# A change to a kernel

A Trainium2 kernel in raw Bass. Each change is traced through the code before it is run; then its result is given, and at the end why.

## The inputs

From the reference program:

~~~python
kernel_name = 'mk_early_fusion_d1_tok_img256_r4_6adcf0'
~~~

The reference program's inputs, by name, type and shape:

~~~text
x: float32 [128, 3, 128, 128]
txt: float32 [128, 32, 64]
L0_tok_ln_p1_g: float32 [3072]
L0_tok_ln_p1_b: float32 [3072]
L0_tok_W_patch: float32 [3072, 64]
L0_tok_b_patch: float32 [64]
L0_tok_ln_p2_g: float32 [64]
L0_tok_ln_p2_b: float32 [64]
L0_tok_cls: float32 [1, 1, 64]
L0_tok_pos: float32 [1, 17, 64]
L0_tok_attn_ln_g: float32 [4, 64]
L0_tok_attn_ln_b: float32 [4, 64]
L0_tok_Wqkv: float32 [4, 64, 768]
L0_tok_Wo: float32 [4, 256, 64]
L0_tok_bo: float32 [4, 64]
L0_tok_ff_ln_g: float32 [4, 64]
L0_tok_ff_ln_b: float32 [4, 64]
L0_tok_W1: float32 [4, 64, 128]
L0_tok_b1: float32 [4, 128]
L0_tok_W2: float32 [4, 128, 64]
L0_tok_b2: float32 [4, 64]
L0_tok_ln_f_g: float32 [64]
L0_tok_ln_f_b: float32 [64]
L0_ffn_W_gat: float32 [64, 16]
L0_ffn_att_src: float32 [4, 4]
L0_ffn_att_dst: float32 [4, 4]
L0_ffn_b_gat: float32 [16]
L0_ffn_ln_gamma: float32 [16]
L0_ffn_ln_beta: float32 [16]
L0_ffn_W1: float32 [4, 64, 128]
L0_ffn_b1: float32 [4, 128]
L0_ffn_W2: float32 [4, 128, 64]
L0_ffn_b2: float32 [4, 64]
L0_ffn_edge_index: int32 [2, 262144]
~~~

## The kernel

This version passes the check below. Parts that the changes do not touch are left out, as marked.

~~~python
from contextlib import ExitStack
import concourse.bass as bass
from concourse import mybir
F32 = mybir.dt.float32
I32 = mybir.dt.int32
U32 = mybir.dt.uint32
BF16 = mybir.dt.bfloat16
ALU = mybir.AluOpType
ACT = mybir.ActivationFunctionType
AX = mybir.AxisListType
B = 128
IMG = 128
PATCH = 32
GRID = IMG // PATCH
CH = 3
PD = CH * PATCH * PATCH
D = 64
NV = GRID * GRID + 1
NTXT = 32
NF = NV + NTXT
LAYERS = 4
HEADS = 4
DH = 64
MLP = 128
EXPERTS = 4
GH = 4
GF = GH * EXPERTS
NODES = B * NF
EDGES = 262144
EPS = 1e-5
MASK = 32768.0
class Chain:
    def __init__(self, eng, sem, per_round, round_no, before=0):
        self.eng, self.sem, self.per_round, self.round_no, self.n = eng, sem, per_round, round_no, 0
        self.before = before
    def step(self, ins):
        ins.then_inc(self.sem, 1)
        self.n += 1
    def settle(self):
        self.eng.wait_ge(self.sem, self.round_no * self.per_round + (self.before + self.n))
    def close(self):
        assert self.n == self.per_round, self.n
def wait_apart(eng, sem, value, passed):
    eng.wait_ge(sem, value)
    eng.sem_inc(passed, 1)
def spread(ap, at, count):
    shape = list(ap.shape)
    shape.insert(at, count)
    return ap.unsqueeze(at).to_broadcast(shape)
# ... lines 50 to 56 left out
    def sb(name, shape, dt=F32):
        return ctx.enter_context(nc.sbuf_tensor(name, shape, dt))
    def ps(name, shape, dt=F32):
        return ctx.enter_context(nc.psum_tensor(name, shape, dt))
    def sem(name):
        sems.append(nc.alloc_semaphore(name))
        return sems[-1]
# ... lines 64 to 66 left out
    for mask, scale in ((left, 1.0), (right, MASK)):
        reps = mask.shape[1]
        pattern = [[0, reps], [1, images * tokens]]
# ... lines 70 to 83 left out
def identity(pool, done, n, ident):
    pool.memset(ident, 0.0).then_inc(done, 1)
    pool.wait_ge(done, n + 1)
    pool.affine_select(out=ident, in_=ident, compare_op=ALU.not_equal, fill=1.0, base=0,
                       pattern=[[-1, ident.shape[1]]], channel_multiplier=1).then_inc(done, 1)
    return n + 2
COLS = EDGES // 128
# ... lines 91 to 93 left out
def edge_rounds(eng, count, body, first=0, rounds=COLS // 8, together=1):
    with eng.Fori(0, 4) as i:
        at = first + i * (rounds // 4)
# ... lines 97 to 101 left out
def embed_and_sort(nc, x, ln1_g, ln1_b, W, b_patch, ln2_g, ln2_b, cls, pos, tokens, edge_index, keys_sorted,
                   count_i, last_counts):
    GI = 16
# ... lines 105 to 108 left out
    WN = D + 2
    PT = NG * GP // 128
    PREP = 4
    EPI = 12
    JC = 8
    NC = PATCH // JC
    HB = 8
# ... lines 116 to 121 left out
    two = range(2)
    with ExitStack() as ctx:
        sb, ps, sem = tools(nc, ctx)
# ... lines 125 to 134 left out
        ones = sb("ones_e", [128, 128])
        ident = sb("ident_e", [WN, WN])
        col_sum = sb("col_sum", [128, D])
        const = sb("const", [128, D])
        rows = sb("rows_e", [128, 3, D])
# ... lines 140 to 142 left out
        stat = sb("stat_e", [128, 4, PT])
        half = sb("half_e", [128, PT])
        accT = sb("accT", [WN, NG * GP])
        y = sb("y_e", [128, PT, D])
        y2 = sb("y2_e", [128, PT, D])
# ... lines 148 to 158 left out
        iota_b = sb("iota_pb", [128, 128, HB], BF16)
# ... lines 160 to 162 left out
        zeros = sb("zeros_p", [128, 128], BF16)
# ... lines 164 to 173 left out
        ident_set = sem("e_ident_set")
# ... lines 175 to 185 left out
        var_ready = sem("e_var_ready")
        rstd_ready = sem("e_rstd_ready")
        chain_sem = sem("e_chain")
        y_ready = sem("e_y_ready")
        out_ready = sem("e_out_ready")
        stored = sem("e_stored")
        edges_in = sem("p_edges_in")
        iota_ready = sem("p_iota")
# ... lines 194 to 200 left out
        hot_ready = [sem(f"p_hot_ready{s}") for s in two]
# ... lines 202 to 499 left out
def run_vit(nc, tokens, ln_g, ln_b, Wqkv, Wo, bo, ff_g, ff_b, W1, b1, W2, b2, f_g, f_b, txt, fused):
    T = VT
    TILES, CT, CHUNKS = VTILES, VCT, VCHUNKS
# ... lines 503 to 513 left out
    with ExitStack() as ctx:
        sb, ps, sem = tools(nc, ctx)
        X = sb("X", [T, TILES, D])
# ... lines 517 to 533 left out
        rows = sb("rows_v", [T, 2, D])
        ident = sb("ident_v", [T, T])
# ... lines 536 to 539 left out
        half = sb("half_v", [T, CT])
# ... lines 541 to 544 left out
        stat = [sb(f"stat_v{n}", [T, 3, CT]) for n in range(2)]
# ... lines 546 to 550 left out
        peak = [sb(f"peak_v{n}", [T, HEADS]) for n in range(3)]
# ... lines 552 to 573 left out
        var_ready = sem("v_var")
        rstd_ready = sem("v_rstd")
# ... lines 576 to 596 left out
        chain = sem("v_chain")
        out_ready = sem("v_out_ready")
        stored = sem("v_stored")
# ... lines 600 to 839 left out
        def _(dve):
# ... lines 841 to 853 left out
            def spread_biases(l):
                small = (psT, psU)[l % 2]
# ... lines 856 to 888 left out
            def statistics(n, c):
                x = X[:, tiles(c), :]
                m = vit_size(c)
                total = stat[n % 2][:, 0, 0:m]
# ... lines 893 to 901 left out
            def normalised(n, kind, l, c, j):
                m = vit_size(c)
                dve.wait_ge(rstd_ready, n)
                rstd = spread(stat[n % 2][:, 2, 0:m], 2, D)
# ... lines 906 to 916 left out
                else:
                    to = xf[:, tiles(c), :]
# ... lines 919 to 923 left out
            for g in slots:
# ... lines 925 to 960 left out
                for n, kind, l, c, j in here:
# ... lines 962 to 968 stand in the diff
    N = CT * T
    CHUNKS = B // IPT // CT
    EH = 2 * D
# ... lines 972 to 977 stand in the diff
        sb, ps, sem = tools(nc, ctx)
        H = sb("H", [T, CHUNKS * CT, D])
        wg = sb("wg", [D, GH, EXPERTS])
# ... lines 981 to 986 left out
        bias = sb("bias_f", [T, EXPERTS * D])
        mask_left = sb("mask_left_f", [128, T], BF16)
        mask_right = sb("mask_right_f", [128, N], BF16)
        ident = sb("ident_f", [T, T])
        maskL = sb("maskL_f", [128, 1, T])
        maskR = sb("maskR_f", [128, CT, T])
        half = sb("half_f", [T, CT])
        peak = sb("peak_f", [T, 1])
# ... lines 995 to 1008 left out
        rows = [sb(f"rows_f{n}", [T, CT, ROW]) for n in two]
        eo = [sb(f"eo_f{n}", [T, CT, EXPERTS * D]) for n in two]
# ... lines 1011 to 1024 left out
        loaded = sem("f_loaded")
        consts = sem("f_consts")
# ... lines 1027 to 1032 stand in the diff
        var_ready = sem("f_var")
        rstd_ready = sem("f_rstd")
# ... lines 1035 to 1066 left out
        def _(sync):
# ... lines 1068 to 1081 left out
            for g in slots:
# ... lines 1083 to 1085 left out
                for c in chunk(g, 4):
                    sync.wait_ge(eo_out, 2 * c + 2)
                    sync.dma_start(by_tile(expert_out)[:, tiles(c), :], eo[c % 2][:]).then_inc(eo_stored[c % 2], 16)
                for c in chunk(g, 3):
                    sync.wait_ge(rows_out, c + 1)
                    sync.dma_start(by_tile(src_table)[:, tiles(c), :], rows[c % 2][:]).then_inc(rows_stored[c % 2], 16)
# ... lines 1092 to 1096 left out
        def _(pool):
            n = block_masks(pool, consts, IPT, NF, maskL[:], maskR[:])
            n = identity(pool, consts, n, ident[:])
            for to in xh1:
                pool.memset(to[:, :, D:D + 1], 1.0).then_inc(consts, 1)
            pool.memset(peak[:], PEAK).then_inc(consts, 1)
            pool.memset(half[:], -0.5).then_inc(consts, 1)
            pool.wait_ge(consts, n + 4)
# ... lines 1105 to 1110 stand in the diff
                    for c in chunk(g, lag):
                        k += 1
                        pool.wait_ge(var_ready, k)
                        pool.tensor_tensor(stat[:, 2, :], stat[:, 1, :], half[:], ALU.pow).then_inc(rstd_ready, 1)
                if g == 1:
                    pool.wait_ge(ends_ready, 2)
                    pool.partition_all_reduce(ends[:, 1, :, :].rearrange("p n r -> p (n r)"),
                                              ends[:, 0, :, :].rearrange("p n r -> p (n r)"), 128,
                                              bass.bass_isa.ReduceOp.max).then_inc(ends_all, 1)
# ... lines 1120 to 1221 left out
        def _(dve):
            a_chain, b_chain, d_chain = Steps(dve, chain_a), Steps(dve, chain_b), Steps(dve, chain_d)
# ... lines 1224 to 1239 left out
            by_head = wg_ext[:, 0:TF].rearrange("k (h f) -> k h f", f=HF)
# ... lines 1241 to 1245 left out
            dve.reduce_sum(wg_ext[0:D, TF:ROW].rearrange("k (n h) -> k n h", n=2), w_att[:], AX.X).then_inc(w_ready, 1)
            def decode_tokens():
# ... lines 1248 to 1252 left out
                dve.reduce_max(ends[:, 0, 0, :], empty[:].rearrange(per_round, r=ROUNDS), AX.X).then_inc(ends_ready, 1)
                dve.wait_ge(ends_ready, 1)
# ... lines 1255 to 1260 stand in the diff
                d_chain.settle()
                d_chain.step(dve.tensor_copy(start_i[:, 0:ROUNDS], start_f[:]))
                d_chain.step(dve.tensor_scalar(place_f[:], start_f[:], float(REACH), None, ALU.is_ge))
# ... lines 1264 to 1284 left out
            for g in slots:
                first, second = chunk(g, 0), chunk(g, 2)
# ... lines 1287 to 1332 left out
                for c in second:
# ... lines 1334 to 1336 left out
                    dve.tensor_scalar(stat2[:, 1, :], stat2[:, 0, :], 1.0 / D, EPS, ALU.mult, ALU.add)\
                        .then_inc(var_ready, 1)
                for c in chunk(g, 4):
                    expert_rows(c, 0)
                for c in second:
                    dve.wait_ge(rstd_ready, k2)
# ... lines 1343 to 1354 left out
                if g == 0:
                    decode_tokens()
# ... lines 1357 to 1369 stand in the diff
        src_rows = sb("src_rows", [128, NF, ROW])
        raw_bound = sb("raw_bound", [128, NF, GH])
        bound = sb("bound", [128, NF, GH])
# ... lines 1373 to 1387 stand in the diff
        from_dst = sb("from_dst", [128, RB, GH])
        ex = sb("ex_r", [128, RB, GH])
        hot_b = [sb(f"hot_b{n}", [128, 128, RB], BF16) for n in two]
# ... lines 1391 to 1393 left out
        picked = sb("picked", [128, RB * NF * GH])
        spread_val = [sb(f"spread_val{s}", [128, HB * NF * TF]) for s in two]
        psum = ps("psum_r", [128, 8 * 512])
# ... lines 1397 to 1409 stand in the diff
        chain = sem("r_chain")
        hot_ready = sem("r_hot_ready")
        turned = sem("r_turned")
        turned_out = sem("r_turned_out")
        cast = sem("r_cast")
        dst_ready = sem("r_dst_ready")
        dst_taken = sem("r_dst_taken")
# ... lines 1417 to 1421 left out
        sums_read = sem("r_sums_read")
        passed = sem("r_passed")
        act_passed = sem("r_act_passed")
        pe_passed = sem("r_pe_passed")
        dve_passed = sem("r_dve_passed")
        block = ctx.enter_context(nc.Block())
        def columns(r):
            return bass.ds(r * RB, RB)
# ... lines 1430 to 1442 left out
        def start_of(eng, r):
            return eng.value_load(start_i[0:1, bass.ds(r, 1)], min_val=0, max_val=NF - WIN)
# ... lines 1445 to 1448 left out
        def both_paths(eng, path):
            wide = eng.value_load(wide_i[0:1, 0:1], min_val=0, max_val=1)
            with eng.If(wide < 1):
                path(False)
            with eng.If(wide > 0):
                path(True)
        @block.sync
# ... lines 1456 to 1461 stand in the diff
            def next_nodes(n, r):
                pool.tensor_copy(node[n][:], source[:, columns(r)]).then_inc(copied, 1)
            def gather(n):
                for k in range(RB):
                    pool.indirect_dma_start(
                        gathered[n][:, k, :], None, src_table,
                        bass.IndirectOffsetOnAxis(ap=node[n][:, k:k + 1].bitcast(U32), axis=0))\
# ... lines 1469 to 1482 stand in the diff
                    pool.wait_ge(src_taken, r + 1)
                    pool.sem_inc(passed, 1)
                    pool.wait_ge(copied, r + 2)
                    pool.sem_inc(passed, 1)
                    gather(1 - n)
# ... lines 1488 to 1496 stand in the diff
            def widen(n):
                act.activation(hot_f[n][:], hot_b[n][:].rearrange("p i k -> p k i"), ACT.Copy).then_inc(cast, 1)
            def exps():
                act.activation(ex[:], logit[:, 2, :, :], ACT.Exp).then_inc(exp_ready, 1)
            def path(wide):
                act.wait_ge(turned, 1)
# ... lines 1503 to 1508 stand in the diff
                act.wait_ge(logit_ready, 1)
                exps()
                def pair(at):
                    for n in two:
                        r = at + n
                        act.wait_ge(src_in[n], 16 * RB * (at // 2 + 1))
                        act.activation(node[n][:], source[:, columns(r + 2)], ACT.Copy).then_inc(copied, 1)
                        for s in two:
                            wait_apart(act, batch_used[s], r + 1, act_passed)
                        act.wait_ge(hot_ready, r + 2)
                        widen(1 - n)
# ... lines 1520 to 1524 left out
                edge_pairs(act, count, pair)
# ... lines 1526 to 1539 stand in the diff
                    last.then_inc(turned, 1)
                def target_rows(start):
                    for k in range(RB):
                        for n in range(PARTS):
                            rows = dst_parts[:, n, :] if wide else dst_parts[:, n, bass.ds(start * GH, WIN * GH)]
                            last = pe.matmul(dst_psum(wide, k), hot_T[:, k * 128:(k + 1) * 128], rows,
                                             start=(n == 0), stop=(n == PARTS - 1), skip_group_check=True)
                    last.then_inc(dst_ready, 1)
                def add_up(s, n, place):
                    for k in range(HB):
                        base = k * width * TF
                        hot = hot_f[n][:, s * HB + k, :]
                        if wide:
                            for b, size in sums:
                                at = base + b * HALF * TF
                                last = pe.matmul(psum[:, b * 512:b * 512 + size], hot, spread_val[s][:, at:at + size],
                                                 start=False, stop=False, skip_group_check=True)
                        else:
                            last = pe.matmul(psum[:, bass.ds(place, WIN * TF)], hot,
# ... lines 1559 to 1574 stand in the diff
                        place = None if wide else place_of(pe, r)
                        after = None if wide else start_of(pe, r + 2)
                        wait_apart(pe, turned_out, r + 2, pe_passed)
                        pe.wait_ge(hot_ready, r + 3)
                        targets(n)
                        wait_apart(pe, cast, r + 1, pe_passed)
                        pe.wait_ge(batch_ready[0], r + 2)
                        add_up(0, n, place)
                        wait_apart(pe, dst_taken, r + 2, pe_passed)
                        pe.wait_ge(turned_out, r + 3)
                        target_rows(after)
                        pe.wait_ge(batch_ready[1], r + 2)
# ... lines 1587 to 1593 stand in the diff
        @block.vector
        def _(dve):
            ch = Steps(dve, prep)
# ... lines 1597 to 1614 stand in the diff
                    left = rest[:]
            for s in two:
# ... lines 1617 to 1651 stand in the diff
                    tokens = iota_f[:, 0:NF] if wide else iota_f[:, bass.ds(start, WIN)]
                    picks = picked[:, 0:RB * width * GH].rearrange("p (k t h) -> p k t h", k=RB, h=GH)
                    ch.step(dve.tensor_tensor(hots(n, wide), spread(tok[:, columns(r)], 2, width),
                                              spread(tokens, 1, RB), ALU.is_equal))
                    ch.settle()
                    dve.sem_inc(dve_passed, 1)
# ... lines 1658 to 1667 left out
                    last.then_inc(dst_taken, 1)
                    dve.wait_ge(dst_taken, r + 1)
                    ch.step(dve.reduce_sum(from_dst[:], picks.rearrange("p k t h -> p k h t"), AX.X))
                    dve.wait_ge(src_in[n], landed)
                    dve.sem_inc(dve_passed, 1)
# ... lines 1673 to 1679 left out
                    dve.tensor_tensor(logit[:, 2, :, :], logit[:, 0, :, :], logit[:, 1, :, :],
                                      ALU.subtract).then_inc(logit_ready, 1)
# ... lines 1682 to 1686 left out
                def spread_values(s, n):
                    at = slice(s * HB, (s + 1) * HB)
                    dve.tensor_tensor(spread_val[s][:, 0:HB * width * TF]
# ... lines 1690 to 1697 stand in the diff
                    for n in two:
                        r = at + n
                        dve.wait_ge(turned, r + 1)
                        dve.sem_inc(dve_passed, 1)
                        dve.wait_ge(cast, r + 1)
                        one_hot(n, r + 2)
                        for s in two:
                            dve.wait_ge(batch_ready[s], r + 1)
                            dve.sem_inc(dve_passed, 1)
                        logits(1 - n, r + 1, 16 * RB * (at // 2 + (1 + n)))
                        for s in two:
                            if s == 0:
                                dve.wait_ge(src_taken, r + 2)
                                dve.sem_inc(dve_passed, 1)
                            dve.wait_ge(batch_used[s], r + 1)
                            spread_values(s, n)
# ... lines 1714 to 1759 stand in the diff
        out_parts = sem("m_out_parts")
# ... lines 1761 to 1836 stand in the diff
    def step(self, ins):
        ins.then_inc(self.sem, 1)
        self.n += 1
    def settle(self):
        self.eng.wait_ge(self.sem, self.n)
RB = 8
ROUNDS = COLS // RB
PAD = 3
HF = EXPERTS + 1
TF = GH * HF
ROW = TF + 2 * GH
WIN = 16
BANK = 512 // TF
REACH = BANK - WIN + 1
BANKS = -(-(NF - WIN + 1) // REACH)
# ... lines 1852 to 1868 left out
def vit_chunks(slot, at, layers=range(LAYERS)):
# ... lines 1870 to 1882 left out
        at = i * (COLS // 16)
        with eng.If(at * 8 < count):
            edge_rounds(eng, count, body, at, COLS // 16, 2)
def early_fusion(nc, x, txt, ln1_g, ln1_b, W_patch, b_patch, ln2_g, ln2_b, cls, pos, attn_g, attn_b, Wqkv, Wo, bo,
# ... lines 1887 to 1892 left out
    hidden = scratch("hidden", (NODES, D))
    expert_out = scratch("expert_out", (NODES, EXPERTS * D))
    src_table = scratch("src_table", (NODES, ROW))
    with ExitStack() as ctx:
        sb, _, _ = tools(nc, ctx)
        keys_sorted = sb("keys_sorted", [128, COLS])
        count_i = sb("count_i", [128, 2], I32)
        last_counts = sb("last_counts", [128, NF])
        embed_and_sort(nc, x, ln1_g, ln1_b, W_patch, b_patch, ln2_g, ln2_b, cls, pos, tokens, edge_index,
                       keys_sorted, count_i, last_counts)
        agg = sb("agg", [128, NF, GF + GH])
        run_vit(nc, tokens, attn_g, attn_b, Wqkv, Wo, bo, ff_g, ff_b, W1, b1, W2, b2, f_g, f_b, txt, fused)
# ... lines 1905 to 1914 stand in the diff
        'L0_tok_W1', 'L0_tok_b1', 'L0_tok_W2', 'L0_tok_b2', 'L0_tok_ln_f_g', 'L0_tok_ln_f_b',
# ... lines 1916 to 1936 left out
~~~

## The check

Each version is built for the chip and then run in the instruction-level simulator with its race detector on. The run must end, and the outputs must be finite and agree with the reference within bounds. A version can fail by a data race, a semaphore race, a deadlock, NaN or inf, wrong values, a read of memory that it has not written, or a refusal by the build. The simulator fills memory that was never written with NaN and refuses most reads of bytes that still belong to an earlier tile.

## Change 1, to the kernel above

~~~diff
--- before.py
+++ after.py
@@ -962,7 +962,7 @@
                     normalised(n, kind, l, c, j)
             ch.settle()
 def fuse_and_expert(nc, fused, gat_w, att_src, att_dst, W1, b1, W2, b2, hidden, src_table, expert_out, keys_sorted,
-                    edges):
+                    edges, fixed):
     IPT = 2
     T = IPT * NF
     CT = 4
@@ -972,6 +972,7 @@
     PEAK = -float(D)
     LOADS = ((0, 1), (1, 2), (2, 6), (6, CHUNKS))
     source, img, tok, start_i, place_i, wide_i = edges
+    iota_f, iota_b, ident_r, ident_b, zeros = fixed
     slots = range(CHUNKS + 5)
     two = range(2)
     with ExitStack() as ctx:
@@ -1027,6 +1028,7 @@
         masks_ready = sem("f_masks_ready")
         ones_set = sem("f_ones_set")
         w_ready = sem("f_w_ready")
+        fixed_set = sem("f_fixed_set")
         chain_a = sem("f_chain_a")
         chain_b = sem("f_chain_b")
         chain_d = sem("f_chain_d")
@@ -1105,6 +1107,9 @@
             for i, to in enumerate(hT2):
                 pool.memset(to[D:D + 1, :], 1.0).then_inc(consts, 1)
                 pool.wait_ge(consts, n + 5 + i)
+            pool.iota(iota_f[:], pattern=[[1, 128]], base=0, channel_multiplier=0,
+                      allow_small_or_imprecise_dtypes=True).then_inc(fixed_set, 1)
+            identity(pool, fixed_set, 1, ident_r[:])
             k = 0
             for g in slots:
                 for stat, lag in ((stat1, 0), (stat2, 2)):
@@ -1255,6 +1260,10 @@
                 d_chain.step(dve.tensor_scalar(empty[:], tok[:, 0:COLS], -1.0, None, ALU.mult))
                 d_chain.settle()
                 dve.reduce_max(ends[:, 0, 1, :], empty[:].rearrange(per_round, r=ROUNDS), AX.X).then_inc(ends_ready, 1)
+                dve.wait_ge(fixed_set, 3)
+                dve.memset(zeros[:], 0.0)
+                dve.tensor_copy(iota_b[:], spread(iota_f[:], 2, RB))
+                d_chain.step(dve.tensor_copy(ident_b[:], ident_r[:]))
             def decode_places():
                 dve.wait_ge(ends_all, 1)
                 d_chain.step(dve.tensor_scalar(start_f[:], ends[:, 1, 1, :], -1.0, float(NF - WIN), ALU.mult, ALU.min))
@@ -1357,13 +1366,14 @@
                 if g == 2:
                     decode_places()
             d_chain.settle()
-def route_edges(nc, count_i, last_counts, src_table, edges, agg):
+def route_edges(nc, count_i, last_counts, src_table, edges, fixed, agg, mix_loads):
     HB = RB // 2
     HALF = (NF + 1) // 2
     SLOPE = 0.2
     PARTS = 3
     CHAIN = 4
     source, img, tok, start_i, place_i, wide_i = edges
+    iota_f, iota_b, ident_f, ident, zeros = fixed
     two = range(2)
     with ExitStack() as ctx:
         sb, ps, sem = tools(nc, ctx)
@@ -1373,15 +1383,12 @@
         rest = sb("rest", [128, NF, GH])
         dst_parts = sb("dst_parts", [128, PARTS, NF * GH], BF16)
         top = sb("top", [128, 2, GH])
+        top_all = sb("top_all", [GH, 1])
+        top_diag = sb("top_diag", [GH, GH])
+        ones = sb("ones_r", [GH, 128])
         last_row = sb("last_row", [128, ROW])
         z = sb("z_r", [128, 2, NF, GH])
-        dense = sb("dense", [128, NF, TF])
         from_last = sb("from_last", [128, NF, TF])
-        zeros = sb("zeros_r", [128, 512])
-        iota_f = sb("iota_r", [128, 128])
-        iota_b = sb("iota_rb", [128, 128, RB], BF16)
-        ident_f = sb("ident_rf", [128, 128])
-        ident = sb("ident_r", [128, 128], BF16)
         node = [sb(f"node_{n}", [128, RB], I32) for n in two]
         gathered = [sb(f"gathered{n}", [128, RB, ROW]) for n in two]
         logit = sb("logit", [128, 3, RB, GH])
@@ -1397,13 +1404,15 @@
         nodes_in = sem("r_nodes_in")
         prep = sem("r_prep")
         top_ready = sem("r_top_ready")
-        top_all = sem("r_top_all")
+        top_turned = sem("r_top_turned")
+        diag_ready = sem("r_diag")
+        top_spread = sem("r_top_spread")
+        top_here = sem("r_top_here")
+        mix_in = sem("r_mix_in")
         last_in = sem("r_last_in")
         dense_logit = sem("r_dense_logit")
         dense_exp = sem("r_dense_exp")
-        iota_ready = sem("r_iota")
-        ident_set = sem("r_ident")
-        decoded = sem("r_decoded")
+        parts_ready = sem("r_parts_ready")
         copied = sem("r_copied")
         src_in = [sem(f"r_src_in{n}") for n in two]
         src_taken = sem("r_src_taken")
@@ -1456,6 +1465,9 @@
         def _(sync):
             sync.dma_start(src_rows[:], src_table.rearrange("(b t) f -> b t f", t=NF)).then_inc(nodes_in, 16)
             sync.dma_start(last_row[:], src_table[NODES - 1].partition_broadcast(128)).then_inc(last_in, 16)
+            for to, source_rows in mix_loads:
+                sync.dma_start(to, source_rows).then_inc(mix_in, 16)
+            sync.wait_ge(mix_in, 16 * len(mix_loads))
         @block.gpsimd
         def _(pool):
             count = pool.value_load(count_i[0:1, 0:1], min_val=0, max_val=COLS)
@@ -1469,14 +1481,8 @@
                         .then_inc(src_in[n], 16)
             for n in two:
                 next_nodes(n, n)
-            pool.iota(iota_f[:], pattern=[[1, 128]], base=0, channel_multiplier=0,
-                      allow_small_or_imprecise_dtypes=True).then_inc(iota_ready, 1)
-            identity(pool, ident_set, 0, ident_f[:])
             pool.wait_ge(copied, 1)
             gather(0)
-            pool.wait_ge(top_ready, 1)
-            pool.partition_all_reduce(top[:, 1, :], top[:, 0, :], 128, bass.bass_isa.ReduceOp.max)\
-                .then_inc(top_all, 1)
             def pair(at):
                 for n in two:
                     r = at + n
@@ -1488,9 +1494,6 @@
             edge_pairs(pool, count, pair)
         @block.scalar
         def _(act):
-            act.wait_ge(dense_logit, 1)
-            act.activation(z[:], z[:], ACT.Exp).then_inc(dense_exp, 1)
-            act.wait_ge(decoded, 1)
             count = act.value_load(count_i[0:1, 0:1], min_val=0, max_val=COLS)
             def out_of_psum(wide):
                 act.activation(hot_T[:], turned_psum(wide), ACT.Copy).then_inc(turned_out, 1)
@@ -1503,6 +1506,8 @@
                 out_of_psum(wide)
                 act.wait_ge(hot_ready, 1)
                 widen(0)
+                act.wait_ge(dense_logit, 1)
+                act.activation(z[:], z[:], ACT.Exp).then_inc(dense_exp, 1)
                 wait_apart(act, dst_ready, 1, act_passed)
                 act.wait_ge(turned, 2)
                 out_of_psum(wide)
@@ -1526,14 +1531,15 @@
             both_paths(act, path)
         @block.tensor
         def _(pe):
-            pe.wait_ge(decoded, 1)
+            small = psum[:, 6 * 512:7 * 512]
+            pe.wait_ge(top_ready, 2)
+            pe.transpose(small[0:GH, 0:128], top[:, 0, :], ident_f[:]).then_inc(top_turned, 1)
+            pe.wait_ge(diag_ready, 1)
+            pe.matmul(small[:, 128:128 + GH], ones[:], top_diag[:], start=True, stop=True).then_inc(top_spread, 1)
             count = pe.value_load(count_i[0:1, 0:1], min_val=0, max_val=COLS)
             def path(wide):
                 sums = [(0, HALF * TF), (1, (NF - HALF) * TF)] if wide else [(n, BANK * TF) for n in range(BANKS)]
                 width = NF if wide else WIN
-                for n, size in sums:
-                    pe.matmul(psum[:, n * 512:n * 512 + size], zeros[:, 0:128], zeros[:, 0:size],
-                              start=True, stop=False, skip_group_check=True)
                 def targets(n):
                     for k in range(RB):
                         last = pe.transpose(turned_psum(wide)[:, k * 128:(k + 1) * 128], hot_b[n][:, :, k], ident[:])
@@ -1559,16 +1565,22 @@
                                              spread_val[s][:, base:base + WIN * TF],
                                              start=False, stop=False, skip_group_check=True)
                     last.then_inc(batch_used[s], 1)
-                for n in two:
-                    start = None if wide else start_of(pe, n)
-                    if n:
-                        wait_apart(pe, turned_out, n, pe_passed)
-                    pe.wait_ge(hot_ready, n + 1)
-                    targets(n)
-                    if n:
-                        wait_apart(pe, dst_taken, n, pe_passed)
-                    pe.wait_ge(turned_out, n + 1)
-                    target_rows(start)
+                first = [None if wide else start_of(pe, n) for n in two]
+                if wide:
+                    pe.wait_ge(top_here, 1)
+                pe.wait_ge(hot_ready, 1)
+                targets(0)
+                wait_apart(pe, parts_ready, 1, pe_passed)
+                pe.wait_ge(turned_out, 1)
+                target_rows(first[0])
+                pe.wait_ge(hot_ready, 2)
+                targets(1)
+                for n, size in sums:
+                    pe.matmul(psum[:, n * 512:n * 512 + size], zeros[:, 0:128], zeros[:, 0:size],
+                              start=True, stop=False, skip_group_check=True)
+                wait_apart(pe, dst_taken, 1, pe_passed)
+                pe.wait_ge(turned_out, 2)
+                target_rows(first[1])
                 def pair(at):
                     for n in two:
                         r = at + n
@@ -1587,7 +1599,7 @@
                         add_up(1, n, place)
                 edge_pairs(pe, count, pair)
                 for n, size in sums:
-                    last = pe.matmul(psum[:, n * 512:n * 512 + size], zeros[:, 0:128], zeros[:, 0:size],
+                    last = pe.matmul(psum[:, n * 512:n * 512 + 1], zeros[:, 0:128], zeros[:, 0:1],
                                      start=False, stop=True, skip_group_check=True)
                 last.then_inc(sums_ready, 1)
             both_paths(pe, path)
@@ -1597,18 +1609,25 @@
             by_head = lambda t: t.rearrange("p t (h f) -> p t h f", f=HF)
             a_src, a_dst = src_rows[:, :, TF:TF + GH], src_rows[:, :, TF + GH:ROW]
             rows = by_head(src_rows[:, :, 0:TF])
-            ch.step(dve.memset(zeros[:], 0.0))
-            dve.wait_ge(iota_ready, 1)
-            ch.step(dve.tensor_copy(iota_b[:], spread(iota_f[:], 2, RB)))
+            def one_hot(n, r):
+                dve.tensor_tensor(hot_b[n][:], spread(img[:, columns(r)], 1, 128), iota_b[:], ALU.is_equal)\
+                    .then_inc(hot_ready, 1)
+            for n in two:
+                one_hot(n, n)
+            dve.memset(ones[:], 1.0).then_inc(top_ready, 1)
             dve.wait_ge(nodes_in, 16)
             dve.reduce_max(top[:, 0, :], a_src.rearrange("p t h -> p h t"), AX.X).then_inc(top_ready, 1)
-            dve.wait_ge(ident_set, 2)
-            ch.step(dve.tensor_copy(ident[:], ident_f[:]))
             left = a_dst
             for n in range(PARTS):
                 part = dst_parts[:, n, :].rearrange("p (t h) -> p t h", h=GH)
                 ch.step(dve.tensor_copy(part, left))
                 ch.settle()
+                if n == 0:
+                    dve.wait_ge(top_turned, 1)
+                    ch.step(dve.reduce_max(top_all[:], psum[0:GH, 6 * 512:6 * 512 + 128], AX.X))
+                if n == 1:
+                    dve.tensor_scalar(top_diag[:], ident_f[0:GH, 0:GH], top_all[:, 0:1], None, ALU.mult)\
+                        .then_inc(diag_ready, 1)
                 if n < PARTS - 1:
                     ch.step(dve.tensor_tensor(rest[:], left, part, ALU.subtract))
                     ch.settle()
@@ -1617,35 +1636,34 @@
                 dve.sem_inc(batch_used[s], 1)
                 dve.sem_inc(batch_ready[s], 1)
             dve.sem_inc(src_taken, 1)
-            dve.sem_inc(decoded, 1)
-            dve.wait_ge(top_all, 1)
+            dve.sem_inc(parts_ready, 1)
             ch.step(dve.tensor_tensor(z[:, 0, :, :], a_src, a_dst, ALU.add))
-            ch.step(dve.tensor_tensor(raw_bound[:], a_dst, spread(top[:, 1, :], 1, NF), ALU.add))
-            ch.settle()
-            ch.step(dve.scalar_tensor_tensor(bound[:], raw_bound[:], SLOPE, raw_bound[:], ALU.mult, ALU.max))
             dve.wait_ge(last_in, 16)
             ch.step(dve.tensor_tensor(z[:, 1, :, :], a_dst, spread(last_row[:, TF:TF + GH], 1, NF), ALU.add))
+            dve.wait_ge(top_spread, 1)
+            dve.tensor_copy(top[:, 1, :], psum[:, 6 * 512 + 128:6 * 512 + 128 + GH]).then_inc(top_here, 1)
             ch.settle()
             z_flat = z[:].rearrange("p n t h -> p (n t h)")
             ch.step(dve.scalar_tensor_tensor(z_flat, z_flat, SLOPE, z_flat, ALU.mult, ALU.max))
+            dve.wait_ge(top_here, 1)
+            ch.step(dve.tensor_tensor(raw_bound[:], a_dst, spread(top[:, 1, :], 1, NF), ALU.add))
+            ch.settle()
+            ch.step(dve.scalar_tensor_tensor(bound[:], raw_bound[:], SLOPE, raw_bound[:], ALU.mult, ALU.max))
             ch.settle()
             dve.tensor_tensor(z[:], z[:], spread(bound[:], 1, 2), ALU.subtract).then_inc(dense_logit, 1)
             dve.wait_ge(dense_exp, 1)
             ch.step(dve.tensor_tensor(z[:, 1, :, :], z[:, 1, :, :], spread(last_counts[:], 2, GH), ALU.mult))
-            ch.settle()
-            ch.step(dve.tensor_tensor(by_head(dense[:]), rows, spread(z[:, 0, :, :], 3, HF), ALU.mult))
+            ch.step(dve.tensor_tensor(by_head(agg[:]), rows, spread(z[:, 0, :, :], 3, HF), ALU.mult))
+            ch.settle()
             ch.step(dve.tensor_tensor(by_head(from_last[:]), spread(z[:, 1, :, :], 3, HF),
                                       spread(last_row[:, 0:TF].rearrange("p (h f) -> p h f", f=HF), 1, NF),
                                       ALU.mult))
             ch.settle()
-            ch.step(dve.tensor_tensor(dense[:], dense[:], from_last[:], ALU.add))
+            ch.step(dve.tensor_tensor(agg[:], agg[:], from_last[:], ALU.add))
             ch.settle()
             count = dve.value_load(count_i[0:1, 0:1], min_val=0, max_val=COLS)
             def path(wide):
                 width = NF if wide else WIN
-                def one_hot(n, r):
-                    dve.tensor_tensor(hot_b[n][:], spread(img[:, columns(r)], 1, 128), iota_b[:], ALU.is_equal)\
-                        .then_inc(hot_ready, 1)
                 def logits(n, r, landed):
                     ch = Chain(dve, chain, CHAIN, r)
                     start = None if wide else start_of(dve, r)
@@ -1690,8 +1708,6 @@
                                       .rearrange("p (k t f) -> p k t f", k=HB, f=TF),
                                       spread(hots(n, wide)[:, at, :], 3, TF), spread(val(n)[:, at, :], 2, width),
                                       ALU.mult).then_inc(batch_ready[s], 1)
-                for n in two:
-                    one_hot(n, n)
                 logits(0, 0, 16 * RB)
                 values(0, 0)
                 def pair(at):
@@ -1714,46 +1730,34 @@
                         values(1 - n, r + 1)
                 edge_pairs(dve, count, pair)
                 dve.wait_ge(sums_ready, 1)
-                if wide:
-                    for n, at in enumerate((slice(0, HALF), slice(HALF, NF))):
-                        size = (at.stop - at.start) * TF
-                        dve.tensor_tensor(agg[:, at, :],
-                                          psum[:, n * 512:n * 512 + size].rearrange("p (t f) -> p t f", f=TF),
-                                          dense[:, at, :], ALU.add).then_inc(sums_read, 1)
-                    dve.wait_ge(sums_read, 2)
-                else:
-                    dve.tensor_copy(agg[:], dense[:]).then_inc(sums_read, 1)
-                    for n in range(BANKS):
-                        at = slice(n * REACH, min(n * REACH + BANK, NF))
-                        size = (at.stop - at.start) * TF
-                        dve.wait_ge(sums_read, n + 1)
-                        dve.tensor_tensor(agg[:, at, :], agg[:, at, :],
-                                          psum[:, n * 512:n * 512 + size].rearrange("p (t f) -> p t f", f=TF),
-                                          ALU.add).then_inc(sums_read, 1)
-                    dve.wait_ge(sums_read, BANKS + 1)
+                places = (slice(0, HALF), slice(HALF, NF)) if wide else \
+                    [slice(n * REACH, min(n * REACH + BANK, NF)) for n in range(BANKS)]
+                for n, at in enumerate(places):
+                    size = (at.stop - at.start) * TF
+                    if n:
+                        dve.wait_ge(sums_read, n)
+                    dve.tensor_tensor(agg[:, at, :], agg[:, at, :],
+                                      psum[:, n * 512:n * 512 + size].rearrange("p (t f) -> p t f", f=TF),
+                                      ALU.add).then_inc(sums_read, 1)
+                dve.wait_ge(sums_read, len(places))
             both_paths(dve, path)
-def mix_experts(nc, agg, hidden, expert_out, b_gat, gamma, beta, out):
+def mix_experts(nc, agg, hid, eo, affine, out):
     with ExitStack() as ctx:
         sb, ps, sem = tools(nc, ctx)
-        hid = sb("hid", [128, NF, D])
-        eo = sb("eo_m", [128, NF, EXPERTS * D])
         part = [sb(f"part{n}", [128, NF, D]) for n in range(2)]
-        rows = sb("rows_m", [128, 3, GF])
         den = sb("den", [128, NF, GH])
         y = sb("y_m", [128, NF, GF])
         y2 = sb("y2_m", [128, NF, GF])
         stat = sb("stat_m", [128, 4, NF])
-        half = sb("half_m", [128, NF])
+        beta_sum = sb("beta_sum", [128, EXPERTS])
         score = sb("score", [128, NF, EXPERTS])
         rank = sb("rank", [128, NF, EXPERTS])
-        better = sb("better", [128, NF])
+        better = sb("better", [128, NF, EXPERTS])
         gate = sb("gate", [128, NF, EXPERTS])
-        rows_in = sem("m_rows_in")
-        hid_in = sem("m_hid_in")
-        eo_in = sem("m_eo_in")
-        half_set = sem("m_half_set")
+        eps = sb("eps_m", [128, 1])
+        rank_set = sem("m_rank_set")
         var_ready = sem("m_var")
-        rstd_ready = sem("m_rstd")
+        dev_ready = sem("m_dev")
         shifted = sem("m_shifted")
         exped = sem("m_exped")
         chain = sem("m_chain")
@@ -1761,76 +1765,78 @@
         out_ready = sem("m_out_ready")
         stored = sem("m_stored")
         block = ctx.enter_context(nc.Block())
-        by_node = lambda t: t.rearrange("(b t) f -> b t f", t=NF)
+        PIECES = ((0, 25), (25, NF))
         @block.sync
         def _(sync):
-            for n, row in enumerate((b_gat, gamma, beta)):
-                sync.dma_start(rows[:, n, :], row.partition_broadcast(128)).then_inc(rows_in, 16)
-            sync.dma_start(hid[:], by_node(hidden)).then_inc(hid_in, 16)
-            sync.dma_start(eo[:], by_node(expert_out)).then_inc(eo_in, 16)
-            sync.wait_ge(out_ready, 1)
-            sync.dma_start(out, hid[:]).then_inc(stored, 16)
-            sync.wait_ge(stored, 16)
+            for n, (first, end) in enumerate(PIECES):
+                sync.wait_ge(out_ready, n + 1)
+                sync.dma_start(out[:, first:end, :], hid[:, first:end, :]).then_inc(stored, 16)
+            sync.wait_ge(stored, 16 * len(PIECES))
         @block.gpsimd
         def _(pool):
-            pool.memset(half[:], -0.5).then_inc(half_set, 1)
-            pool.wait_ge(half_set, 1)
-            pool.wait_ge(var_ready, 1)
-            pool.tensor_tensor(stat[:, 2, :], stat[:, 1, :], half[:], ALU.pow).then_inc(rstd_ready, 1)
+            pool.memset(eps[:], EPS).then_inc(rank_set, 1)
+            for e in range(EXPERTS):
+                pool.memset(rank[:, :, e], float(e)).then_inc(rank_set, 1)
         @block.scalar
         def _(act):
+            act.wait_ge(rank_set, 1)
+            act.wait_ge(var_ready, 1)
+            act.activation(stat[:, 1, :], stat[:, 0, :], ACT.Sqrt, bias=eps[:, 0:1], scale=1.0 / GF).then_inc(dev_ready, 1)
             act.wait_ge(shifted, 1)
             act.activation(gate[:], gate[:], ACT.Exp).then_inc(exped, 1)
         @block.vector
         def _(dve):
-            ch = Chain(dve, chain, 41, 0)
+            ch = Steps(dve, chain)
             def then(ins):
                 ch.step(ins)
                 ch.settle()
             split = lambda t: t.rearrange("p t (h e) -> p t h e", e=EXPERTS)
-            sums = agg[:].rearrange("p t (h f) -> p t h f", f=EXPERTS + 1)
-            total, var, rstd, mean = (stat[:, n, :] for n in range(4))
+            sums = agg[:].rearrange("p t (h f) -> p t h f", f=HF)
+            total, dev, rstd, peak = (stat[:, n, :] for n in range(4))
             then(dve.tensor_scalar(den[:], sums[:, :, :, EXPERTS], 1e-16, None, ALU.add))
+            ch.step(dve.reduce_sum(beta_sum[:], affine[:, 2, :].rearrange("p (h e) -> p e h", e=EXPERTS), AX.X))
             then(dve.reciprocal(den[:], den[:]))
             then(dve.tensor_tensor(split(y[:]), sums[:, :, :, 0:EXPERTS], spread(den[:], 3, EXPERTS), ALU.mult))
-            dve.wait_ge(rows_in, 48)
-            then(dve.tensor_tensor(y[:], y[:], spread(rows[:, 0, :], 1, NF), ALU.add))
+            then(dve.tensor_tensor(y[:], y[:], spread(affine[:, 0, :], 1, NF), ALU.add))
             then(dve.reduce_sum(total, y[:], AX.X))
             then(dve.scalar_tensor_tensor(y2[:], spread(total, 2, GF), -1.0 / GF, y[:], ALU.mult, ALU.add))
             then(dve.tensor_tensor(y[:], y2[:], y2[:], ALU.mult))
-            then(dve.reduce_sum(total, y[:], AX.X))
-            dve.tensor_scalar(var, total, 1.0 / GF, EPS, ALU.mult, ALU.add).then_inc(var_ready, 1)
-            dve.wait_ge(rstd_ready, 1)
-            then(dve.tensor_tensor(y[:], y2[:], spread(rstd, 2, GF), ALU.mult))
-            then(dve.tensor_tensor(y2[:], y[:], spread(rows[:, 1, :], 1, NF), ALU.mult))
-            then(dve.tensor_tensor(y[:], y2[:], spread(rows[:, 2, :], 1, NF), ALU.add))
-            then(dve.reduce_sum(score[:], y[:].rearrange("p t (h e) -> p t e h", e=EXPERTS), AX.X))
-            then(dve.tensor_scalar(score[:], score[:], 1.0 / GH, None, ALU.mult))
-            for e in range(EXPERTS):
-                then(dve.memset(rank[:, :, e], float(e)))
-            for e in range(EXPERTS):
-                for j in range(e):
-                    then(dve.tensor_tensor(better[:], score[:, :, e], score[:, :, j], ALU.is_gt))
-                    then(dve.tensor_tensor(rank[:, :, j], rank[:, :, j], better[:], ALU.add))
-                    then(dve.tensor_tensor(rank[:, :, e], rank[:, :, e], better[:], ALU.subtract))
-            then(dve.reduce_max(mean, score[:], AX.X))
-            dve.tensor_tensor(gate[:], score[:], spread(mean, 2, EXPERTS), ALU.subtract).then_inc(shifted, 1)
+            dve.reduce_sum(total, y[:], AX.X).then_inc(var_ready, 1)
+            dve.wait_ge(var_ready, 1)
+            then(dve.tensor_tensor(y[:], y2[:], spread(affine[:, 1, :], 1, NF), ALU.mult))
+            ch.step(dve.tensor_scalar(beta_sum[:], beta_sum[:], 1.0 / GH, None, ALU.mult))
+            ch.step(dve.reduce_sum(score[:], y[:].rearrange("p t (h e) -> p t e h", e=EXPERTS), AX.X))
+            dve.wait_ge(dev_ready, 1)
+            ch.step(dve.reciprocal(rstd, dev))
+            ch.settle()
+            then(dve.scalar_tensor_tensor(score[:], score[:], 1.0 / GH, spread(rstd, 2, EXPERTS), ALU.mult, ALU.mult))
+            then(dve.tensor_tensor(score[:], score[:], spread(beta_sum[:], 1, NF), ALU.add))
+            then(dve.reduce_max(peak, score[:], AX.X))
+            dve.tensor_tensor(gate[:], score[:], spread(peak, 2, EXPERTS), ALU.subtract).then_inc(shifted, 1)
+            dve.wait_ge(rank_set, 1 + EXPERTS)
+            for apart in range(1, EXPERTS):
+                n = EXPERTS - apart
+                then(dve.tensor_tensor(better[:, :, 0:n], score[:, :, apart:], score[:, :, 0:n], ALU.is_gt))
+                then(dve.tensor_tensor(rank[:, :, 0:n], rank[:, :, 0:n], better[:, :, 0:n], ALU.add))
+                then(dve.tensor_tensor(rank[:, :, apart:], rank[:, :, apart:], better[:, :, 0:n], ALU.subtract))
+            then(dve.tensor_scalar(rank[:], rank[:], 1.5, None, ALU.is_lt))
             dve.wait_ge(exped, 1)
-            then(dve.tensor_scalar(rank[:], rank[:], 1.5, None, ALU.is_lt))
             then(dve.tensor_tensor(gate[:], gate[:], rank[:], ALU.mult))
             then(dve.reduce_sum(total, gate[:], AX.X))
-            then(dve.reciprocal(var, total))
-            then(dve.tensor_tensor(gate[:], gate[:], spread(var, 2, EXPERTS), ALU.mult))
-            dve.wait_ge(hid_in, 16)
-            dve.wait_ge(eo_in, 16)
-            ch.close()
-            for e in range(EXPERTS):
-                dve.tensor_tensor(part[e % 2][:], eo[:, :, e * D:(e + 1) * D], spread(gate[:, :, e], 2, D), ALU.mult)\
-                    .then_inc(out_parts, 1)
-                dve.wait_ge(out_parts, 2 * e + 1)
-                dve.tensor_tensor(hid[:], hid[:], part[e % 2][:], ALU.add).then_inc(out_parts, 1)
-                dve.wait_ge(out_parts, 2 * e + 2)
-            dve.sem_inc(out_ready, 1)
+            then(dve.reciprocal(rstd, total))
+            then(dve.tensor_tensor(gate[:], gate[:], spread(rstd, 2, EXPERTS), ALU.mult))
+            n = 0
+            for first, end in PIECES:
+                for e in range(EXPERTS):
+                    at = slice(first, end)
+                    p = part[e % 2][:, at, :]
+                    dve.tensor_tensor(p, eo[:, at, e * D:(e + 1) * D], spread(gate[:, at, e], 2, D), ALU.mult)\
+                        .then_inc(out_parts, 1)
+                    dve.wait_ge(out_parts, n + 1)
+                    dve.tensor_tensor(hid[:, at, :], hid[:, at, :], p, ALU.add).then_inc(out_parts, 1)
+                    n += 2
+                    dve.wait_ge(out_parts, n)
+                dve.sem_inc(out_ready, 1)
 class Steps:
     def __init__(self, eng, sem):
         self.eng, self.sem, self.n = eng, sem, 0
@@ -1905,10 +1911,18 @@
         edges = (sb("source", [128, COLS + PAD * RB], I32), sb("img_r", [128, COLS + PAD * RB], BF16),
                  sb("tok_r", [128, COLS + PAD * RB]), sb("start_i", [128, ROUNDS + PAD], I32),
                  sb("place_i", [128, ROUNDS + PAD], I32), sb("wide_i", [128, 1], I32))
+        fixed = (sb("iota_r", [128, 128]), sb("iota_rb", [128, 128, RB], BF16), sb("ident_rf", [128, 128]),
+                 sb("ident_r", [128, 128], BF16), sb("zeros_r", [128, 512]))
         fuse_and_expert(nc, fused, gat_w, att_src, att_dst, eW1, eb1, eW2, eb2, hidden, src_table, expert_out,
-                        keys_sorted, edges)
-        route_edges(nc, count_i, last_counts, src_table, edges, agg)
-        mix_experts(nc, agg, hidden, expert_out, b_gat, gamma, beta, out)
+                        keys_sorted, edges, fixed)
+        hid = sb("hid", [128, NF, D])
+        eo = sb("eo_m", [128, NF, EXPERTS * D])
+        affine = sb("affine", [128, 3, GF])
+        by_node = lambda t: t.rearrange("(b t) f -> b t f", t=NF)
+        mix_loads = [(affine[:, n, :], row.partition_broadcast(128)) for n, row in enumerate((b_gat, gamma, beta))]
+        mix_loads += [(hid[:], by_node(hidden)), (eo[:], by_node(expert_out))]
+        route_edges(nc, count_i, last_counts, src_table, edges, fixed, agg, mix_loads)
+        mix_experts(nc, agg, hid, eo, affine, out)
 _INS = ['x', 'txt', 'L0_tok_ln_p1_g', 'L0_tok_ln_p1_b', 'L0_tok_W_patch', 'L0_tok_b_patch',
         'L0_tok_ln_p2_g', 'L0_tok_ln_p2_b', 'L0_tok_cls', 'L0_tok_pos', 'L0_tok_attn_ln_g',
         'L0_tok_attn_ln_b', 'L0_tok_Wqkv', 'L0_tok_Wo', 'L0_tok_bo', 'L0_tok_ff_ln_g', 'L0_tok_ff_ln_b',
~~~

### Trace

1. The hunks, in order.
   - `fuse_and_expert` takes `fixed`, adds `fixed_set`, fills `iota_f` and `ident_r` on Pool, and fills `zeros`, `iota_b` and `ident_b` on DVE.
   - `route_edges` drops `dense`, its local constants and `decoded`. It adds `top_all`, `top_diag`, `ones`, new semaphores and five `mix_loads` DMAs on `mix_in`.
   - Pool loses its iota, identity and all-reduce. ACT's dense exponential moves into `path`. PE transposes and spreads the maxima through PSUM bank 6, and its prologue and closing matmuls change.
   - DVE reorders its preparation, writes `agg` directly and merges the final sums.
   - `mix_experts` receives loaded buffers, uses a ScalarE Sqrt, vectorises the ranks and stores in two pieces.

2. Constants. Pool's iota raises `fixed_set` to 1 and the memset inside `identity(pool, fixed_set, 1, ident_r[:])` raises it to 2. The helper waits for 2, and the select makes 3. DVE's `dve.wait_ge(fixed_set, 3)` therefore covers both arrays. Could Pool be waiting on DVE at that point? The code sits before the slot loop, and the printed waits before it are on `consts`, which Pool raises itself. `zeros` and `iota_b` carry no increment, but the following `ident_b` copy is a chain step on the same FIFO engine, and `d_chain.settle()` closes the function. Every array is written before `route_edges` starts.

3. Space. `fixed` is 512 + 2048 + 512 + 256 + 2048 = 5376 bytes per partition. `hid` is 49·64·4 = 12544, `eo` is 49·256·4 = 50176 and `affine` is 192. Large printed items in the route block are `spread_val` at 2·15680, edges plus keys near 29 KB, `picked` 6272 and `src_rows` 5488. The whole cannot be formed because allocations are left out, but the printed items leave tens of KiB under the usable 208 KiB.

4. Early loads. `hid` and `eo` are allocated before the route block and live through the mix. All five DMAs raise `mix_in`, and the only wait is for 80, the full total, so no partial count is trusted. Were the DRAM stores of `hidden` and `expert_out` finished? The closing waits in the fuse block's sync stream are left out. `src_table` from that block was already read at this same place.

5. The maximum. DVE raises `top_ready` by the `ones` memset and then by the reduction, and PE waits for 2. The transpose gives [4,128] fp32 from [128,4] and a 128-square identity, 128 columns in bank 6. DVE waits for `top_turned` at n = 0, reduces into `top_all` and settles after `rest`. At n = 1 it multiplies `ident_f[0:4,0:4]` by `top_all` and raises `diag_ready`. The matmul has K = 4 with lhsT `ones` [4,128] and rhs [4,4], so every partition gets the four maxima. Its write to bank 6 follows `diag_ready`, hence follows DVE's read. The operands suit their engines: PSUM is read by VectorE only, and TensorE reads SBUF.

6. Could PE's next writes meet DVE's copy out of bank 6? In the wide path `pe.wait_ge(top_here, 1)` comes before `targets(0)`. In the narrow path nothing waits. BANK = 25, REACH = 10 and BANKS = 4, so narrow sums use banks 0 to 3; a turned batch needs 1024 bf16, one bank, and target rows need 8·64 fp32, one bank. Five other banks would hold this, with bank 6 untouched, whereas wide needs more. The definitions of `turned_psum` and `dst_psum` are left out, so the exact banks cannot be read; no printed line puts them in bank 6.

7. Prologue waits, traced for deadlock. `hot_ready` reaches 2 at DVE's start. PE finishes its part of the maximum, then does `targets(0)`, raising `turned` to 1. ACT empties it (`turned_out` 1), widens, and waits for `dense_logit`. DVE reaches that after `top_here`, which needs only PE's earlier matmul. PE needs `parts_ready`, which DVE raises after its parts loop, before `top_spread`. PE then does `target_rows(first[0])` (`dst_ready` 1), `targets(1)` (`turned` 2) and the zeroing, then waits for `dst_taken` 1. ACT passes `dst_ready` 1 and `turned` 2, giving `turned_out` 2. DVE gets `dense_exp`, then `logits(0, …)` takes `dst_ready` 1 and gives `dst_taken` 1. No cycle is present.

8. Reuse in that prologue. Overwriting the turned bank with `targets(1)` follows `turned_out` 1. ACT's second write of `hot_T` follows `dst_ready` 1, so the first rows have been consumed. The zeroing now comes after `targets(1)` but before any `add_up`. The Trainium skill's PSUM page states that `first_mm` clears a whole bank's bits and later matmuls add where set; zero data with set bits over 500 columns is what `start=False` accumulation needs.

9. Removed `decoded`. It ordered DVE's initial `batch_used` increments before PE's. PE now waits for `parts_ready`, raised after them, before any `add_up`. ACT passes `dense_logit`, also later. Pool's former wait for `top_ready` served only the removed all-reduce.

10. The closing matmuls write one column of zero per bank. Matmuls complete in program order, per the Trainium skill's TensorE page, so `sums_ready` still stands for all sums; a zero in column 0 changes nothing.

11. Dense part. `z[:, 1]` is scaled, `agg` is made from `z[:, 0]`, and a settle comes before `from_last` reads `z[:, 1]`. `z`'s in-place step settles before the `bound` subtraction. The final narrow slices are 0:25, 10:35, 20:45 and 30:49, overlapping; `dve.wait_ge(sums_read, n)` separates them. Wide has two slices.

12. Mix. ACT waits for `rank_set` 1: Pool is FIFO and `eps` is its first instruction, with each core in order, so 1 stands for `eps`. Sqrt computes sqrt(total/16 + eps), and DVE reciprocates it after `dev_ready`. Score is sum of y2·gamma over heads, times rstd/4, plus beta_sum/4: algebraically the earlier mean. `beta_sum` is settled several steps before being scaled in place. `total` is overwritten only after `dev_ready`.

13. Ranks. For apart = 1, 2, 3, n = 3, 2, 1 covers each pair once, adding to the lower index and subtracting from the higher, as before. Each instruction is settled, and the Pool seeds are awaited by `rank_set` 5. Output: `out_parts` runs to 8 and then 16. `part[0]` is rewritten at e = 2 only after the count 2 and 4 waits. The first store reads rows 0:25 while DVE writes rows 25:49, disjoint bytes; `out_ready` is raised after the last add was awaited.

14. Weighing. No wait cycle, stale operand or changed formula is found. The riskiest new access is DVE's copy of bank 6 beside PE's `targets(0)`: wide is closed by `pe.wait_ge(top_here, 1)`, and narrow rests on banks whose definitions are not printed but for which there is room. Left-out store waits are a smaller doubt. The forecast is that the version passes.

Verdict before the run: it passes the check (chance of passing: 78 in 100).

### Result

The version failed with a semaphore race.

~~~text
SemaphoreRace: Activation (I-10560) increments semaphore 112:r_copied from 2 to 3 and is not ordered after Pool (I-10390)'s wait for it >= 2, which can be met by Pool (I-10307) (incremented it to 2) and also by this update: on hardware the wait may pass after either.
~~~

## Trying a fix

Activation's update of `r_copied` from 2 to 3 is the node copy for r = 0 in its `pair`. Pool's wait for 2 is `pool.wait_ge(copied, r + 2)` at r = 0, and its intended second count is `next_nodes(1, 1)`. Activation waits for `src_in[0]`, filled by `gather(0)`, but `pool.wait_ge(copied, 1)` puts only the first copy before that gather. Nothing else here orders the second copy before Activation's update. The change removed `identity(pool, ident_set, 0, ident_f[:])`, whose inner wait counted a memset queued after both copies, and the all-reduce behind them. Step 9 missed that side effect. Activation's increment must follow the second copy's completion. Waiting for 2 before `gather(0)` supplies this through `src_in[0]`; later `copied` increments are all Activation's, so they follow one another.

~~~diff
--- before.py
+++ after.py
@@ -1482,5 +1482,5 @@
             for n in two:
                 next_nodes(n, n)
-            pool.wait_ge(copied, 1)
+            pool.wait_ge(copied, 2)
             gather(0)
             def pair(at):
~~~

Both Pool copies are counted before the first gather, and Activation's first increment waits for that gather to land, so it follows the increments that make 2. The two copies are queued earlier on Pool without waits, so the new wait cannot deadlock. No count or space changes. What remains is a fault hidden so far, most likely in the PSUM bank 6 reuse or in the rewritten mix. Chance of passing: 80 in 100.

The patched version passed the check.

The pass confirms that the race on `copied` is gone and that no other fault showed; the patched version was not run on a chip. The patch cures the fault. It gives up issuing `gather(0)` while the second node copy may still run. An `act.wait_ge(copied, 2)` before Activation's first node copy in the edge loop should give the same order and keep that overlap, but was not tried.

## Why change 1 failed

The rule behind the message: an increment that a `>=` wait does not count, but that could also meet it in place of one it counts, must be ordered after the wait, or after the increments that the wait counts; it races when it is ordered after neither. Before the change DVE awaited `iota_ready`, `ident_set` and `top_all`, all raised by Pool work behind both copies, before raising `dense_logit`, which ACT awaited. Harm on a chip is unclear: Pool's queue is FIFO, but the Trainium skill's GPSIMD page says consecutive instructions are no barrier between Q7 cores, while the gather and the long ACT prologue leave the small copy much time.

The trace in hindsight. Step 9 stopped too early: "Pool's former wait for `top_ready` served only the removed all-reduce." It looked at what the wait protected for its own instruction and never asked what the all-reduce's `top_all` increment ordered for other engines. Following it from Pool to DVE's `dve.wait_ge(top_all, 1)`, to `dense_logit`, to ACT's exponential shows a printed chain from the second `next_nodes` to ACT that the diff deletes. Steps 2 and 9 missed two more: the iota's `iota_ready` and the identity's `ident_set`, which DVE awaited before it raised `decoded` and `dense_logit` for ACT.

Step 7 ran the prologue for deadlock but never listed the producers of `copied`, and no step visited `gather` or the node copy in ACT's `pair`. Such a list would have led to `pool.wait_ge(copied, r + 2)` at r = 0; the patch leaves that wait alone and raises the count of the earlier one before `gather(0)`.

A smaller slip is in step 3: edges plus keys is 28912 + 2072 + 4 = 30988 bytes, not near 29 KB. The space conclusion is unaffected. Step 6 also miscounts: four banks of narrow sums, one turned batch and one bank of target rows make six banks, not five, and seven remain beside bank 6.

To carry over. When a change removes an instruction or moves it to another engine, follow the removed increment through every later wait. Then list the producers of each semaphore that two engines raise, and check for every wait that each increment it does not count is still ordered after the wait or after the increments it counts.
